# A change to a kernel

A Trainium2 kernel in Tile for eight cores. Each change is traced through the code before it is run; then its result is given, and at the end why.

## The inputs

From the reference program:

~~~python
kernel_name = 'mk_adj_resnorm_d2_adj_r2_2051e1'
_drawn_inputs = setup_float32
def setup_float32(seed: int=0):
    np.random.seed(seed)
    _w = jnp.asarray
    def _rec_inputs():
        import jax
        import jax.numpy as jnp
        _gk = jax.random.key(0)
        x = -0.000929 + 1 * jax.random.normal(jax.random.fold_in(_gk, 1), (8192, 64), jnp.float32)
        _a = jax.random.bernoulli(jax.random.fold_in(_gk, 2), 0.000976562, (8192, 8192))
        _a = jnp.logical_or(_a, jnp.swapaxes(_a, -1, -2))
        _a = jnp.logical_or(_a, jnp.eye(8192, dtype=bool))
        _af = _a.astype(jnp.float32)
        _af = _af * jax.random.uniform(jax.random.fold_in(_gk, 3), (8192, 8192), jnp.float32, 0.05, 0.0423436)
        adj = _af
        return (x, adj)
    x, adj = _rec_inputs()
    def _L0_gnn_setup():
        import jax, jax.numpy as jnp
        import numpy as np
        N, F_IN, F_OUT, K = (8192, 64, 64, 3)
        key = jax.random.key(0)
        k1, k2, k3, k4 = jax.random.split(key, 4)
        x = jax.random.normal(k1, (N, F_IN), dtype=jnp.float32)
        L_tilde = jax.random.normal(k2, (N, N), dtype=jnp.float32) / np.float32(np.sqrt(N))
        stdv = 1.0 / np.sqrt(F_OUT)
        weights = jax.random.uniform(k3, (K + 1, F_IN, F_OUT), dtype=jnp.float32, minval=-stdv, maxval=stdv)
        bias = jax.random.uniform(k4, (F_OUT,), dtype=jnp.float32, minval=-stdv, maxval=stdv)
        return {'x': x, 'L_tilde': L_tilde, 'weights': weights, 'bias': bias}
    _L0_gnn_all = _L0_gnn_setup()
    _L0_gnn_in = {k: v for k, v in _L0_gnn_all.items() if k in ('weights', 'bias')}
    del _L0_gnn_all
    def _L1_gnn_setup():
        import jax, jax.numpy as jnp
        import numpy as np
        N = 5000
        DIM = 64
        F_CONST = 1.0
        B_CONST = 0.1
        R_CONST = 0.01
        key = jax.random.key(0)
        k1, k2 = jax.random.split(key)
        t = jnp.zeros((1,), dtype=jnp.float32)
        x = jax.random.uniform(k1, (N, DIM), dtype=jnp.float32)
        A = jax.random.uniform(k2, (N, N), dtype=jnp.float32)
        return {'t': t, 'x': x, 'A': A}
    _L1_gnn_all = _L1_gnn_setup()
    _L1_gnn_in = {k: v for k, v in _L1_gnn_all.items() if k in ('t',)}
    del _L1_gnn_all
    return {'x': x, 'adj': adj, 'L0_gnn_weights': _L0_gnn_in['weights'], 'L0_gnn_bias': _L0_gnn_in['bias'], 'L1_gnn_t': _L1_gnn_in['t']}
def setup_float32(seed=0):
    import zlib
    import numpy as np
    out = dict(_drawn_inputs(seed))
    spreads = {}
    factors = {}
    for name, (base, spread) in spreads.items():
        noise = np.random.default_rng([zlib.crc32(name.encode()), seed]).standard_normal(out[name].shape)
        drawn = base * np.exp(spread * noise) if base else spread * noise
        out[name] = jnp.asarray(drawn.astype(out[name].dtype))
    for name, factor in factors.items():
        out[name] = (out[name] * factor).astype(out[name].dtype)
    return out
def setup_inputs():
    return {k: jnp.asarray(v).astype(jnp.bfloat16) for k, v in setup_float32(0).items()}
~~~

## The kernel

This version passes the check below.

~~~python
import concourse.bass as bass
from concourse import mybir
from concourse.masks import make_identity
BF = mybir.dt.bfloat16
F32 = mybir.dt.float32
U32 = mybir.dt.uint32
ADD = mybir.AluOpType.add
SUB = mybir.AluOpType.subtract
MUL = mybir.AluOpType.mult
AF = mybir.ActivationFunctionType
ET = mybir.EngineType
GROUPS = [list(range(8))]
EPS = 1e-5
PAT = "R p f -> S p R f"
CHUNKS = [(rb, 0, 8) for rb in range(7)] + [(7, 0, 4), (7, 4, 2), (7, 6, 1), (7, 7, 1)]
OUT_PIECES = [(0, 4), (4, 2), (6, 2)]
def input_shard_spec():
    eight = ("core_a", "core_b", "hbm")
    return {"x": (eight, None), "adj": (eight, None)}
def kernel(tc, ins, outs):
    nc = tc.nc
    adj, x, w, bias = ins["adj"], ins["x"], ins["L0_gnn_weights"], ins["L0_gnn_bias"]
    av = adj.rearrange("(a i rb) (c q f) -> rb q i a c f", a=4, i=32, rb=8, c=8, q=4, f=256)
    with (
        tc.sbuf_pool(name="keep", bufs=1) as keep,
        tc.sbuf_pool(name="stage", bufs=10) as stage,
        tc.sbuf_pool(name="small", bufs=4) as small,
        tc.psum_pool(name="acc", bufs=1) as pacc,
        tc.psum_pool(name="pmisc", bufs=1) as pmisc,
    ):
        G1 = keep.tile([128, 8, 512], BF, name="G1")
        G2 = [keep.tile([128, 8, 64], BF, name=f"G2_{r}") for r in range(8)]
        G3 = [keep.tile([128, 8, 128], BF, name=f"G3_{r}") for r in range(4)]
        G4 = G2
        GO = [G1[:, :, 64 * r:64 * (r + n)] for r, n in OUT_PIECES]
        shared = [g[:] for g in (G1, *G2, *G3)]
        nsem = 1 + 8 + 4 + 8 + len(OUT_PIECES)
        with (
            tc.collective(replica_groups=GROUPS, shared_outs=shared, sems=nsem) as cc,
            tc.manual_schedule(engines={ET.PE, ET.DVE, ET.Activation, ET.SP}),
        ):
            sems = iter(cc.sems)
            def share(dst, src):
                s = next(sems)
                n = cc.remote_dma_broadcast_einops(dst, src, remote_sem=s, repeat=PAT)
                cc.wait_inc(s, n, acquire=[dst])
            xo = keep.tile([128, 8, 64], BF, name="xo")
            nc.scalar.dma_start(out=xo[:], in_=x.rearrange("(p t) f -> p t f", t=8))
            wt = keep.tile([64, 4, 64], BF, name="wt")
            nc.scalar.dma_start(out=wt[:], in_=w.rearrange("w i o -> i w o"))
            bt = keep.tile([1, 64], BF, name="bt")
            nc.scalar.dma_start(out=bt[:], in_=bias.rearrange("(o f) -> o f", o=1))
            ident = keep.tile([128, 128], BF, name="ident")
            make_identity(nc, ident[:])
            nident = keep.tile([128, 128], BF, name="nident")
            nc.gpsimd.tensor_scalar(nident[:], ident[:], -1.0, None, MUL)
            ones = keep.tile([1, 128], BF, name="ones")
            nc.gpsimd.memset(ones[:], 1.0)
            eps = keep.tile([128, 1], F32, name="eps")
            nc.gpsimd.memset(eps[:], EPS)
            warm = keep.tile([128, 1], F32, name="warm")
            nc.scalar.activation(warm[:], eps[:], AF.Sqrt)
            st, AT, AV = {}, {}, {}
            nload = [0]
            def load(k):
                rb, c0, n = CHUNKS[k]
                for a in range(4):
                    t = stage.tile([128, n, 256], BF, name="st")
                    pieces = [slice(0, 128)] if n == 1 else [slice(32 * q, 32 * q + 32) for q in range(4)]
                    for q, ps in enumerate(pieces):
                        nload[0] += 1
                        eng = nc.scalar if (nload[0] < 24 or rb == 7) and nload[0] % 2 == 0 else nc.sync
                        s = av[rb, :, :, a, c0, :] if n == 1 else av[rb, q, :, a, c0:c0 + n]
                        eng.dma_start(out=t[ps, 0] if n == 1 else t[ps], in_=s)
                    st[k, a] = t
            def flip(k):
                rb, c0, n = CHUNKS[k]
                at = keep.tile([128, n, 4, 128], U32, name=f"AT_{k}")
                for a in range(4):
                    s = st.pop((k, a))[:].rearrange("p c f -> p (c f)").bitcast(U32)
                    if n == 1:
                        s = s.rearrange("p (j b) -> p b j", j=32, b=4)
                        nc.vector.transpose(at[:, 0, :, 32 * a:32 * a + 32], s)
                    else:
                        s = s.rearrange("p (c j b) -> p c b j", c=n, j=32, b=4)
                        nc.vector.transpose(at[:, :, :, 32 * a:32 * a + 32], s)
                v = at[:].rearrange("p c b m -> p (c b m)").bitcast(BF)
                v = v.rearrange("p (c b m two) -> p c b m two", c=n, b=4, m=128, two=2)
                for i in range(n):
                    for t8 in range(8):
                        AT[rb, c0 + i, t8] = v[:, i, t8 // 2, :, t8 % 2]
            def mm(out, lhsT, rhs, start=False, stop=False):
                nc.tensor.matmul(out, lhsT=lhsT, rhs=rhs, start=start, stop=stop, skip_group_check=True)
            load(0)
            pxt = pmisc.tile([64, 8, 128], BF, name="misc")
            for t8 in range(8):
                nc.tensor.transpose(pxt[:, t8, :], xo[:, t8, :], ident[:])
            xT = keep.tile([64, 8, 128], BF, name="xT")
            nc.vector.tensor_copy(xT[:, 0:4], pxt[:, 0:4])
            nc.vector.tensor_copy(xT[:, 4:8], pxt[:, 4:8])
            wh = keep.tile([64, 3, 64], BF, name="wh")
            nc.vector.tensor_scalar(wh[:, 0:2], wt[:, 1:3], 0.5, None, MUL)
            nc.vector.tensor_scalar(wh[:, 2], wt[:, 3], -0.5, None, MUL)
            pb3 = pmisc.tile([128, 8, 64], F32, name="misc")
            for t8 in range(8):
                mm(pb3[:, t8, :], xT[:, t8, :], wt[:, 3, :], start=True, stop=True)
            b3o = keep.tile([128, 512], BF, name="b3o")
            nc.scalar.activation(b3o[:], pb3[:].rearrange("p t f -> p (t f)"), AF.Copy)
            share(G1[:], b3o[:])
            b2o = keep.tile([128, 8, 64], BF, name="b2o")
            P1, P2, P3, P4 = [pacc.tile([128, 8, 64], F32, name=f"P{i}") for i in range(1, 5)]
            for rb in range(8):
                mm(P1[:, rb, :], xT[:, rb, :], wh[:, 1, :], start=rb == 0)
            for rb in range(8):
                mm(P2[:, rb, :], xT[:, rb, :], wh[:, 0, :], start=rb == 0)
                mm(P2[:, rb, :], xT[:, rb, :], wh[:, 2, :])
            for rb in range(8):
                mm(P3[:, rb, :], xT[:, rb, :], wt[:, 0, :], start=rb == 0)
                mm(P3[:, rb, :], xT[:, rb, :], ident[0:64, 0:64])
                mm(P3[:, rb, :], ones[:], bt[:])
            def pass1(rb, c0, n):
                for c in range(c0, c0 + n):
                    for t8 in range(8):
                        mm(P1[:, rb, :], AT[rb, c, t8], G1[:, c, 64 * t8:64 * t8 + 64], stop=c == 7 and t8 == 7)
            def pass2(ro, ri, c0=0, n=8, stop=False):
                for c in range(c0, c0 + n):
                    mm(P2[:, ro, :], AT[ro, c, ri], G2[ri][:, c, :], stop=stop and c == 7)
            for k, (rb, c0, n) in enumerate(CHUNKS):
                if k:
                    load(k)
                flip(k)
                if c0 == 0 and 0 < rb < 7:
                    for ro in range(rb):
                        pass2(ro, rb - 1)
                pass1(rb, c0, n)
                if c0 + n == 8:
                    nc.scalar.activation(b2o[:, rb, :], P1[:, rb, :], AF.Copy, scale=2.0)
                    share(G2[rb][:], b2o[:, rb, :])
                for ri in range(min(rb, 6)):
                    pass2(rb, ri, c0, n)
                if rb < 7:
                    mm(P3[:, rb, :], nident[:], b2o[:, rb, :])
            for ro in range(8):
                pass2(ro, 6)
            mm(P3[:, 7, :], nident[:], b2o[:, 7, :])
            b1o = keep.tile([128, 4, 128], BF, name="b1o")
            for i in range(4):
                for ro in (2 * i, 2 * i + 1):
                    pass2(ro, 7, stop=True)
                nc.scalar.activation(
                    b1o[:, i, :], P2[:, 2 * i:2 * i + 2, :].rearrange("p r f -> p (r f)"), AF.Copy, scale=2.0)
                share(G3[i][:], b1o[:, i, :])
            def rstd_of(mv):
                sd = small.tile([128, 1], F32, name="sd")
                nc.scalar.activation(sd[:], mv[:, 1:2], AF.Sqrt, bias=eps[:])
                rs = small.tile([128, 1], F32, name="rs")
                nc.vector.reciprocal(rs[:], sd[:])
                return rs
            def stats(src):
                st6 = small.tile([128, 6], F32, name="st6")
                nc.vector.bn_stats(st6[:], src)
                mv = small.tile([128, 2], F32, name="mv")
                nc.vector.bn_aggr(mv[:], st6[:])
                return mv
            yb = keep.tile([128, 8, 64], BF, name="yb")
            y32 = keep.tile([128, 8, 64], F32, name="y32")
            def pass3(r, i):
                for ri in (2 * i, 2 * i + 1):
                    for c in range(8):
                        mm(P3[:, r, :], AT[r, c, ri], G3[i][:, c, 64 * (ri % 2):64 * (ri % 2) + 64], stop=ri == 7 and c == 7)
            def fin3(r):
                mv = stats(P3[:, r, :])
                rs = rstd_of(mv)
                nc.vector.tensor_scalar(yb[:, r, :], P3[:, r, :], mv[:, 0:1], rs[:], SUB, MUL)
                nc.vector.tensor_scalar(y32[:, r, :], P3[:, r, :], mv[:, 0:1], rs[:], SUB, MUL)
                share(G4[r][:], yb[:, r, :])
            for i in range(4):
                for r in range(3):
                    pass3(r, i)
                    if i == 3:
                        fin3(r)
            for r in range(3, 8):
                for i in range(4):
                    pass3(r, i)
                fin3(r)
            ob = keep.tile([128, 8, 64], BF, name="ob")
            ov = outs[0].rearrange("(c p r) f -> p c r f", c=8, p=128, r=8)
            def pass4(r, ris):
                for ri in ris:
                    for c in range(8):
                        mm(P4[:, r, :], AT[r, c, ri], G4[ri][:, c, :], start=r == 0 and ri == 0 and c == 0, stop=ri == 7 and c == 7)
            def fin4(r):
                prod = small.tile([128, 64], F32, name="prod")
                sm = small.tile([128, 1], F32, name="sm")
                nc.vector.scalar_tensor_tensor(prod[:], P4[:, r, :], 0.01, y32[:, r, :], MUL, MUL, accum_out=sm[:])
                om = small.tile([128, 1], F32, name="om")
                nc.vector.tensor_scalar(om[:], sm[:], -1.0, 1.0, MUL, ADD)
                z = small.tile([128, 64], F32, name="z")
                nc.vector.tensor_scalar(z[:], y32[:, r, :], 0.9, om[:], MUL, ADD)
                mv = stats(z[:])
                rs = rstd_of(mv)
                nc.vector.tensor_scalar(ob[:, r, :], z[:], mv[:, 0:1], rs[:], SUB, MUL)
                for k, (r0, n) in enumerate(OUT_PIECES):
                    if r == r0 + n - 1:
                        share(GO[k], ob[:, r0:r0 + n, :].rearrange("p r f -> p (r f)"))
                        nc.sync.dma_start(out=ov[:, :, r0:r0 + n, :], in_=GO[k].rearrange("p c (r f) -> p c r f", r=n))
            for r in range(3):
                pass4(r, range(7))
            for r in range(3):
                pass4(r, [7])
                fin4(r)
            for r in range(3, 8):
                pass4(r, range(8))
                fin4(r)
~~~

## The check

Each version is built for the chip and then run in the instruction-level simulator with its race detector on. The run must end, and the outputs must be finite and agree with the reference within bounds. A version can fail by a data race, a semaphore race, a deadlock, NaN or inf, wrong values, a read of memory that it has not written, or a refusal by the build. The simulator fills memory that was never written with NaN and refuses most reads of bytes that still belong to an earlier tile. Tile gives a tile its slot at its first write; tiles of one tag take their slots in the order in which the code first writes them, while other ready work may be reordered; a deadlock over slots is found when the kernel is built.

## Change 1, to the kernel above

~~~diff
--- before.py
+++ after.py
@@ -12,7 +12,7 @@
 GROUPS = [list(range(8))]
 EPS = 1e-5
 PAT = "R p f -> S p R f"
-CHUNKS = [(rb, 0, 8) for rb in range(7)] + [(7, 0, 4), (7, 4, 2), (7, 6, 1), (7, 7, 1)]
+CHUNKS = [(rb, 0, 8) for rb in range(6)] + [(7, 0, 6), (6, 0, 8), (7, 6, 1), (7, 7, 1)]
 OUT_PIECES = [(0, 4), (4, 2), (6, 2)]
 def input_shard_spec():
     eight = ("core_a", "core_b", "hbm")
@@ -25,7 +25,8 @@
         tc.sbuf_pool(name="keep", bufs=1) as keep,
         tc.sbuf_pool(name="stage", bufs=10) as stage,
         tc.sbuf_pool(name="small", bufs=4) as small,
-        tc.psum_pool(name="acc", bufs=1) as pacc,
+        tc.psum_pool(name="pacc", bufs=3) as pacc,
+        tc.psum_pool(name="p2", bufs=1) as pp2,
         tc.psum_pool(name="pmisc", bufs=1) as pmisc,
     ):
         G1 = keep.tile([128, 8, 512], BF, name="G1")
@@ -69,7 +70,7 @@
                     pieces = [slice(0, 128)] if n == 1 else [slice(32 * q, 32 * q + 32) for q in range(4)]
                     for q, ps in enumerate(pieces):
                         nload[0] += 1
-                        eng = nc.scalar if (nload[0] < 24 or rb == 7) and nload[0] % 2 == 0 else nc.sync
+                        eng = nc.scalar if nload[0] < 24 and nload[0] % 2 == 0 else nc.sync
                         s = av[rb, :, :, a, c0, :] if n == 1 else av[rb, q, :, a, c0:c0 + n]
                         eng.dma_start(out=t[ps, 0] if n == 1 else t[ps], in_=s)
                     st[k, a] = t
@@ -108,47 +109,52 @@
             nc.scalar.activation(b3o[:], pb3[:].rearrange("p t f -> p (t f)"), AF.Copy)
             share(G1[:], b3o[:])
             b2o = keep.tile([128, 8, 64], BF, name="b2o")
-            P1, P2, P3, P4 = [pacc.tile([128, 8, 64], F32, name=f"P{i}") for i in range(1, 5)]
+            P2 = [pp2.tile([128, 2, 64], F32, name=f"P2_{i}") for i in range(4)]
+            def p2(r):
+                return P2[r // 2][:, r % 2, :]
             for rb in range(8):
-                mm(P1[:, rb, :], xT[:, rb, :], wh[:, 1, :], start=rb == 0)
+                mm(p2(rb), xT[:, rb, :], wh[:, 0, :], start=rb % 2 == 0)
+                mm(p2(rb), xT[:, rb, :], wh[:, 2, :])
+            pini = pmisc.tile([128, 8, 64], F32, name="misc")
             for rb in range(8):
-                mm(P2[:, rb, :], xT[:, rb, :], wh[:, 0, :], start=rb == 0)
-                mm(P2[:, rb, :], xT[:, rb, :], wh[:, 2, :])
-            for rb in range(8):
-                mm(P3[:, rb, :], xT[:, rb, :], wt[:, 0, :], start=rb == 0)
-                mm(P3[:, rb, :], xT[:, rb, :], ident[0:64, 0:64])
-                mm(P3[:, rb, :], ones[:], bt[:])
+                mm(pini[:, rb, :], xT[:, rb, :], wt[:, 0, :], start=rb == 0)
+                mm(pini[:, rb, :], xT[:, rb, :], ident[0:64, 0:64])
+                mm(pini[:, rb, :], ones[:], bt[:], stop=True)
+            ini = keep.tile([128, 8, 64], F32, name="ini")
+            nc.scalar.activation(ini[:].rearrange("p t f -> p (t f)"), pini[:].rearrange("p t f -> p (t f)"), AF.Copy)
             def pass1(rb, c0, n):
                 for c in range(c0, c0 + n):
                     for t8 in range(8):
-                        mm(P1[:, rb, :], AT[rb, c, t8], G1[:, c, 64 * t8:64 * t8 + 64], stop=c == 7 and t8 == 7)
+                        mm(acc[rb][:], AT[rb, c, t8], G1[:, c, 64 * t8:64 * t8 + 64], stop=c == 7 and t8 == 7)
             def pass2(ro, ri, c0=0, n=8, stop=False):
                 for c in range(c0, c0 + n):
-                    mm(P2[:, ro, :], AT[ro, c, ri], G2[ri][:, c, :], stop=stop and c == 7)
+                    mm(p2(ro), AT[ro, c, ri], G2[ri][:, c, :], stop=stop and c == 7)
+            acc = {}
             for k, (rb, c0, n) in enumerate(CHUNKS):
                 if k:
                     load(k)
                 flip(k)
-                if c0 == 0 and 0 < rb < 7:
-                    for ro in range(rb):
-                        pass2(ro, rb - 1)
+                if c0 == 0 and 0 < k < 7:
+                    for ro in range(k):
+                        pass2(ro, k - 1)
+                if c0 == 0:
+                    acc[rb] = pacc.tile([128, 64], F32, name="acc")
+                    mm(acc[rb][:], xT[:, rb, :], wh[:, 1, :], start=True)
                 pass1(rb, c0, n)
                 if c0 + n == 8:
-                    nc.scalar.activation(b2o[:, rb, :], P1[:, rb, :], AF.Copy, scale=2.0)
+                    nc.scalar.activation(b2o[:, rb, :], acc[rb][:], AF.Copy, scale=2.0)
                     share(G2[rb][:], b2o[:, rb, :])
+                    nc.gpsimd.tensor_tensor(ini[:, rb, :], ini[:, rb, :], b2o[:, rb, :], SUB)
                 for ri in range(min(rb, 6)):
                     pass2(rb, ri, c0, n)
-                if rb < 7:
-                    mm(P3[:, rb, :], nident[:], b2o[:, rb, :])
             for ro in range(8):
                 pass2(ro, 6)
-            mm(P3[:, 7, :], nident[:], b2o[:, 7, :])
             b1o = keep.tile([128, 4, 128], BF, name="b1o")
             for i in range(4):
                 for ro in (2 * i, 2 * i + 1):
                     pass2(ro, 7, stop=True)
                 nc.scalar.activation(
-                    b1o[:, i, :], P2[:, 2 * i:2 * i + 2, :].rearrange("p r f -> p (r f)"), AF.Copy, scale=2.0)
+                    b1o[:, i, :], P2[i][:].rearrange("p r f -> p (r f)"), AF.Copy, scale=2.0)
                 share(G3[i][:], b1o[:, i, :])
             def rstd_of(mv):
                 sd = small.tile([128, 1], F32, name="sd")
@@ -167,19 +173,25 @@
             def pass3(r, i):
                 for ri in (2 * i, 2 * i + 1):
                     for c in range(8):
-                        mm(P3[:, r, :], AT[r, c, ri], G3[i][:, c, 64 * (ri % 2):64 * (ri % 2) + 64], stop=ri == 7 and c == 7)
+                        mm(acc[r][:], AT[r, c, ri], G3[i][:, c, 64 * (ri % 2):64 * (ri % 2) + 64],
+                           start=ri == 0 and c == 0, stop=ri == 7 and c == 7)
             def fin3(r):
-                mv = stats(P3[:, r, :])
+                h = small.tile([128, 64], F32, name="h")
+                nc.vector.tensor_tensor(h[:], acc[r][:], ini[:, r, :], ADD)
+                mv = stats(h[:])
                 rs = rstd_of(mv)
-                nc.vector.tensor_scalar(yb[:, r, :], P3[:, r, :], mv[:, 0:1], rs[:], SUB, MUL)
-                nc.vector.tensor_scalar(y32[:, r, :], P3[:, r, :], mv[:, 0:1], rs[:], SUB, MUL)
+                nc.vector.tensor_scalar(yb[:, r, :], h[:], mv[:, 0:1], rs[:], SUB, MUL)
+                nc.vector.tensor_scalar(y32[:, r, :], h[:], mv[:, 0:1], rs[:], SUB, MUL)
                 share(G4[r][:], yb[:, r, :])
+            for r in range(3):
+                acc[r] = pacc.tile([128, 64], F32, name="acc")
             for i in range(4):
                 for r in range(3):
                     pass3(r, i)
                     if i == 3:
                         fin3(r)
             for r in range(3, 8):
+                acc[r] = pacc.tile([128, 64], F32, name="acc")
                 for i in range(4):
                     pass3(r, i)
                 fin3(r)
@@ -188,11 +200,11 @@
             def pass4(r, ris):
                 for ri in ris:
                     for c in range(8):
-                        mm(P4[:, r, :], AT[r, c, ri], G4[ri][:, c, :], start=r == 0 and ri == 0 and c == 0, stop=ri == 7 and c == 7)
+                        mm(acc[r][:], AT[r, c, ri], G4[ri][:, c, :], start=ri == 0 and c == 0, stop=ri == 7 and c == 7)
             def fin4(r):
                 prod = small.tile([128, 64], F32, name="prod")
                 sm = small.tile([128, 1], F32, name="sm")
-                nc.vector.scalar_tensor_tensor(prod[:], P4[:, r, :], 0.01, y32[:, r, :], MUL, MUL, accum_out=sm[:])
+                nc.vector.scalar_tensor_tensor(prod[:], acc[r][:], 0.01, y32[:, r, :], MUL, MUL, accum_out=sm[:])
                 om = small.tile([128, 1], F32, name="om")
                 nc.vector.tensor_scalar(om[:], sm[:], -1.0, 1.0, MUL, ADD)
                 z = small.tile([128, 64], F32, name="z")
@@ -205,10 +217,12 @@
                         share(GO[k], ob[:, r0:r0 + n, :].rearrange("p r f -> p (r f)"))
                         nc.sync.dma_start(out=ov[:, :, r0:r0 + n, :], in_=GO[k].rearrange("p c (r f) -> p c r f", r=n))
             for r in range(3):
+                acc[r] = pacc.tile([128, 64], F32, name="acc")
                 pass4(r, range(7))
             for r in range(3):
                 pass4(r, [7])
                 fin4(r)
             for r in range(3, 8):
+                acc[r] = pacc.tile([128, 64], F32, name="acc")
                 pass4(r, range(8))
                 fin4(r)
~~~

### Trace

**Step 1. The hunks in order.**
- `CHUNKS`: rows 0 to 5 whole, then `(7, 0, 6)`, `(6, 0, 8)`, `(7, 6, 1)`, `(7, 7, 1)`.
- Pools: `acc` (bufs=1, tags P1 to P4) becomes `pacc` (bufs=3) and `p2` (bufs=1).
- `load`: ACT issues only even pieces below 24.
- `P2` becomes four tiles `P2_0` to `P2_3`; `pini` is a third tile of tag `misc`; `ini` is a new F32 tile in `keep`; `acc` tiles replace P1, P3 and P4.
- Main loop: `0 < k < 7`; acc seed; GpSimd subtract; the two `nident` matmuls go.
- Pass 3: new start flag; `h` is a new tag in `small`.
- Pass 4 and `fin4`: use `acc[r]`.

**Step 2. Does the chunk order still cover every product?**
At k=1..6, `pass2(ro, k - 1)` runs for ro < k. At k=6 that is ro 0..5 with ri=5, and `G2[5]` was shared at k=5. Own-chunk products are `for ri in range(min(rb, 6))`: row 3 takes ri 0,1,2 and gets ri=3 at k=4. Row 7 takes ri 0..5 over c 0..5 at k=6, c=6 at k=8 and c=7 at k=9. Row 6 takes ri 0..5 at k=7. Columns ri=6 and ri=7 follow the loop, after both shares (k=7 and k=9). Every (ro, ri, c) appears once, and its `AT[rb, c0 + i, t8]` was filled by that chunk's `flip`. For n=6 the transpose view is 6·32·4 = 768 U32 words, equal to 6·256/2. Coverage is whole.

**Step 3. Semaphores.**
`share` draws `next(sems)` 1 + 8 + 4 + 8 + 3 times, as `nsem` counts. Rows 6 and 7 still go in the order 6, 7, identically on all cores, each with its own semaphore. The count is unchanged.

**Step 4. PSUM space and slots.**
Each tile is padded to a bank: `pacc` 3, `p2` 4, `misc` 1, together 8 of 8. In pass 1, `acc[7]` opens at k=6 and closes at k=9, while `acc[6]` opens and closes at k=7, so two are live at once. In pass 3, rows 0, 1, 2 hold three slots and their first writes come in that order at i=0. Row 3 waits for a slot that `fin3` frees with a DVE read of `acc[r]`, which needs only earlier work. Pass 4 repeats this shape. `misc` goes pxt, pb3, pini; pini waits for the ACT copy to `b3o`, already ahead of it. No cycle over slots appears.

**Step 5. Written bits.**
The Trainium skill's PSUM page says `first_mm` clears the bits of the whole bank over the written quadrants, and a later matmul overwrites where a bit is clear. In `P2_0`, row 0 starts, then adds `wh[:, 2]`; row 1 has start=False on clear columns 64..127 and overwrites, then adds. `pini` starts only at rb=0, and rows 1..7 overwrite first. Each `acc` is alone in its bank, so its start cannot hurt another sum. Pass 1 is seeded with `start=True`; pass 3 and pass 4 start at ri=0, c=0. The flags hold.

**Step 6. Does the arithmetic of the third sum survive?**
Before, P3 held x·w0 + x + bias − b2 plus products. Now `ini` holds the first three, GpSimd subtracts `b2o[:, rb, :]` when `c0 + n == 8`, once per row, and `h = acc + ini`. Each row of `ini` is written by the ACT copy, lowered once, then read by `fin3`. Tile's dependencies link these accesses, and every row is written before its read.

**Step 7. Operand legality.**
`nc.gpsimd.tensor_tensor` has only SBUF operands, so GpSimd's ban on PSUM is not met. Each Q7 core works its own 16 partitions. `h` takes one PSUM tensor and one SBUF tensor, within VectorE's limit of one PSUM input. `bn_stats` now reads SBUF.

**Step 8. Reuse across cores.**
G4 is G2. A core sends `G4[0]` only after pass 3 has used G3[3] from every core, and each core sends G3[3] after its last `pass2` matmul. GO overwrites G1 after pass 1 everywhere. The gate is untouched.

**Step 9. Loads.**
`load(0)` and `load(1)` fill 8 of 10 stage slots, so ACT's DMAs never wait for a slot. Later loads are all on SP, behind DVE transposes that come in the same order.

**Step 10. SBUF space: do `ini` and `h` fit?**
The total is near the limit, so in bytes per partition:
- G1, G2, G3: 8192 · 3 = 24576.
- xo 1024, wt 512, bt 128, ident, nident and ones 768, eps and warm 64 padded: 2496, running 27072. `nident` is still allocated.
- AT: 64 chunk columns · 2048 = 131072 (48+6+8+1+1 = 64, as before), running 158144.
- xT 2048, wh 384, b3o, b2o, b1o 3072, yb 1024, y32 2048, ob 1024: 9600, running 167744.
- stage: 10 · 4096 = 40960, running 208704.
- small before: prod and z 512, six little tags at 32 each 192, together 704 · 4 = 2816. Old total 211520.

The Trainium skill's SBUF page gives 224 KiB active less 16 KiB of descriptor scratch, 208 KiB or 212992 bytes. The old kernel fits with 1472 to spare.

New: `ini` is 8·64·4 = 2048 and `h` is 256·4 = 1024, together 3072. New total 214592, over by 1600. Without padding of the little tags the sum is still 213960, over by 968. P1 to P4 were in PSUM, so their removal frees nothing here. `keep` has bufs=1 with a distinct name per tile, so `ini` shares no slot; `h` is its own tag with four slots.

**Step 11. Weighing.**
Order, semaphores, PSUM and values close. The SBUF sum does not: about 1 to 1.6 KB past 208 KiB, which would stop the build before any run. The uncertainty is whether the builder reserves the full 16 KiB here; the printed code does not set it. The forecast is a refusal for lack of SBUF space.

Verdict before the run: the build refuses it (chance of passing: 23 in 100).

### Result

The version was refused by the build.

~~~text
ValueError: Not enough space for pool "small" with 3.75 kb per partition, max_allocated=0 in MemoryType.SB. There was 2.03125 kb per partition left
Pool allocated at kernel.py:35
~~~

## Trying a fix

Step 10 found this overflow. The message's 3.75 kb is pool "small", 2816 + 1024 = 3840 bytes with `h`; only 2.03125 kb, 2080 bytes, was left, so 1760 bytes are missing. Letting `y32` reuse `ini` removes 2048 from `keep`.

~~~diff
--- before.py
+++ after.py
@@ -170,5 +170,5 @@
                 return mv
             yb = keep.tile([128, 8, 64], BF, name="yb")
-            y32 = keep.tile([128, 8, 64], F32, name="y32")
+            y32 = ini
             def pass3(r, i):
                 for ri in (2 * i, 2 * i + 1):
~~~

The space left rises from 2080 to 4128 bytes, and `small` asks for 3840, leaving 288. For each row, `fin3` reads `ini` into `h` before writing the normalised row over it; the GpSimd subtraction precedes both, and `fin4` wants only the new value. Tile tracks these accesses. PSUM stays at eight banks. The remaining risk is a fault hidden by the refusal, such as the mixed-dtype GpSimd subtraction or the rotating `acc` tiles; passing is likelier. Chance of passing: 86 in 100.

The patched version passed the check.

The pass confirms that `y32 = ini` supplies the missing space and that the mixed-dtype subtraction and rotating `acc` tiles satisfy the check; the patched version was not run on a chip. The patch cures the fault and gives up no part of the change: `h` already has to be read from a row before that row is rewritten. `nident`, 256 bytes, still has no reader; removing it alone would not be enough.

## Why change 1 failed

The rule is that every SBUF pool must fit in what the earlier pools leave in each partition, and a pool asks for each tag's padded size times its `bufs`. Before the change 4128 bytes were left and `small` asked for 2816. The dropped P1 to P4 lay in PSUM, so they returned nothing to offset `ini` and `h`.

On a chip. The build refuses this version, so no program exists and nothing reaches a chip.

The trace in hindsight. The forecast of a refusal was right, and step 10 decided it. Some of its figures are false by the message: "over by 1600" should be 1760, and "1472 to spare" should be 1312. The same 160 bytes are missing from "over by 968", the count without padding, and the "about 1 to 1.6 KB" of step 11 is too low. The `small` total of step 10 is exact; the 160 bytes lie outside it, and the printed lines do not show whether a further allocation or a lower limit takes them. The message also settles the padding of the little tags, since 3840 / 4 = 960 requires 32 bytes for each of six. Step 11 left open how much SBUF the builder reserves; the result shows that the reservation is at least large enough to refuse. The patched version passed with the chunk order, semaphores, PSUM tiles and flags of steps 2 to 5 unaltered.

To carry over. When a change adds a tag to an SBUF pool, count the padded bytes of each new tag times its `bufs` against the space left; banks freed in PSUM give SBUF nothing.
